# A change to a kernel

A Trainium2 kernel in raw Bass. Each change is traced through the code before it is run; then its result is given, and at the end why.

## The inputs

The reference program's inputs, by name, type and shape:

~~~text
L0_attn_u: float32 [4, 512, 128]
L0_attn_in_proj_w: float32 [560, 128]
L0_attn_conv_w: float32 [128, 1, 4]
L0_attn_conv_b: float32 [128]
L0_attn_out_proj_w: float32 [128, 144]
L0_attn_ln_g: float32 [128]
L0_attn_ln_b: float32 [128]
L0_attn_gn_g: float32 [128]
L0_attn_gn_b: float32 [128]
L0_attn_A_log: float32 [128, 16]
L0_attn_D: float32 [128]
L0_ffn_centroids: float32 [16, 128]
L0_ffn_expert_biases: float32 [16]
L0_ffn_Wr: float32 [16, 128, 128]
L0_ffn_br: float32 [16, 128]
L0_ffn_Ws: float32 [2, 128, 128]
L0_ffn_bs: float32 [2, 128]
~~~

## The kernel

This version passes the check below. Parts that the changes do not touch are left out, as marked.

~~~python
from contextlib import ExitStack
import numpy as np
import concourse.bass as bass
from concourse import mybir
F32 = mybir.dt.float32
BF16 = mybir.dt.bfloat16
ALU = mybir.AluOpType
ACT = mybir.ActivationFunctionType
AX = mybir.AxisListType.X
B, L, D = 4, 512, 128
DS, KW, GN = 16, 4, 8
E = 16
TT = L // 128
NI = D // DS
NG = D // NI
NQ = 4
SP3 = 3
RING = 2 * NQ
HALVES = (slice(0, L // 2), slice(L // 2, L))
DRING = 4
EPS = 1e-5
XP = L + KW - 1
C_ID, C_AVG, C_Y, C_S, C_B, C_G, C_END = np.cumsum([0, 128, 128, NQ * 32, 32, NQ * NI, E]).tolist()
W_DT, W_X, W_Z, W_SBC, W_CEN, W_END = np.cumsum([0] + [D] * 4 + [E]).tolist()
O_RES, O_Y, O_S, O_END = np.cumsum([0] + [D] * 3).tolist()
(V_CW, V_CB, V_LG, V_LB, V_GG, V_GB, V_D, V_BS, V_A, V_EB, V_END) = np.cumsum(
    [0, KW, 1, 1, 1, 1, 1, 1, 2, NG, E]).tolist()
def mamba_moe(nc, x, xT, const, vec, w_in, w_out, w_r, w_s, b_r, out, dt_moved, u_moved):
    with ExitStack() as ctx:
        def sb(name, shape, dt=F32):
            return ctx.enter_context(nc.sbuf_tensor(name, shape, dt))
        def pb(name):
            return ctx.enter_context(nc.psum_tensor(name, [128, L], F32))
        def sem(name):
            return ctx.enter_context(nc.semaphore(name))
# ... lines 36 to 56 left out
        def v(i, n=1):
            return vecs[:, i:i + n]
# ... lines 59 to 106 left out
        LAST_BANKS = (work, g_ps[0])
        work_b = work[:, :].bitcast(BF16)
        def bank(n, first):
            return first if isinstance(n, int) and n == 0 else work
# ... lines 111 to 126 left out
        S = {n: sem(n) for n in names}
        def cols(b):
            return bass.ts(b, L)
        def slot(b):
            return bass.ts(b % 2, L)
        def stepno(b, g):
            return b * NG + (g + 1)
        def ahead(b, g, k):
            return (b, g + k) if g + k < NG else (b + 1, g + k - NG)
        def isfirst(b):
            return isinstance(b, int) and b == 0
        def wait_apart(eng, *pairs):
            pairs = [(name, val if isinstance(val, int) else eng.compute_val(val)) for name, val in pairs]
            eng.wait_ge(S["set_dve"], 1)
            for name, val in pairs:
                eng.wait_ge(S[name], val)
# ... lines 143 to 157 left out
            def parts_out(n, src, moved, out_rdy, parts):
                for s, part in enumerate(parts):
                    wait_apart(eng, (part, n + 1))
                    eng.dma_start(moved[:, 32 * s:32 * s + 32, cols(n)], src[:, s, :]).then_inc(S[out_rdy], 16)
            def parts_in(n, dst, moved, out_rdy, rdy):
                wait_apart(eng, (out_rdy, 16 * SP3 * (n + 1)))
                eng.dma_start(dst[:, :, slot(n)], moved[:, :, cols(n)].rearrange("j r t -> r j t")).then_inc(S[rdy], 16)
            def bc_spread(n):
                wait_apart(eng, ("bc_rows_rdy", n + 1))
                for dst, lo, rdy in ((b_row, 16, "b_row_rdy"), (c_row, 48, "c_row_rdy")):
                    eng.dma_start(dst[:, slot(n)], bc_rows[lo:lo + DS, :].unsqueeze(1).to_broadcast(
                        [DS, NI, L])).then_inc(S[rdy], 16)
            def moves(n):
                if isfirst(n):
                    bc_spread(n)
                parts_out(n, dt3, dt_moved, "dt_parts_out", ("dt_hi", "dt_mid", "dt_lo"))
                if not isfirst(n):
                    bc_spread(n)
                parts_in(n, dt_parts, dt_moved, "dt_parts_out", "dt_parts_rdy")
                parts_out(n, u3, u_moved, "u_parts_out", ("u_hi", "u_mid", "u_lo"))
                parts_in(n, u_parts, u_moved, "u_parts_out", "u_parts_rdy")
            def store(b):
                wait_apart(eng, ("o3_rdy", b + 1))
                eng.dma_start(out[:, cols(b)], o3[:, :]).then_inc(S["out_done"], 16)
# ... lines 182 to 192 left out
        def _(dve):
            def inc(ins, name):
                ins.then_inc(S[name], 1)
            dve.memset(eps_t[:, :], EPS)
            dve.memset(eps2_t[:, :], EPS * EPS)
            dve.memset(one_t[:, :], 1.0)
            dve.memset(top2[:, :, :], -1.0)
            inc(dve.memset(xpad[:, :].rearrange("p (b t) -> p b t", b=B)[:, :, 0:KW - 1], 0.0), "set_dve")
            def ln_stats(k, lo, hi):
                for t in range(lo * TT, hi * TT):
                    last = dve.bn_stats(st1[:, t, :], x_tok[:, t, :])
                inc(last, "ln_stats")
                wait_apart(dve, ("ln_stats", k))
                for t in range(lo * TT, hi * TT):
                    last = dve.bn_aggr(mv1[:, t, :], st1[:, t, :])
                inc(last, "ln_mv")
            def shifts(k, lo, hi):
                tok = slice(lo * TT, hi * TT)
                dve.wait_ge(S["ln_mv"], k)
                for r, nm, rdy, done in ((r1, nm1, "ln1_rstd", "ln1_shift"), (r2, nm2, "ln2_rstd", "ln2_shift")):
                    dve.wait_ge(S[rdy], k)
                    inc(dve.scalar_tensor_tensor(nm[:, tok], mv1[:, tok, 0], -1.0, r[:, tok], ALU.mult, ALU.mult), done)
            def bc_e(t2):
                return t2[:, :].unsqueeze(2).to_broadcast([128, TT, E])
            def rt1(n):
                dve.wait_ge(S["pe_score"], n + 1)
                inc(dve.tensor_tensor(sc[:, :, :], bank(n, s_ps)[:, 0:TT * E].rearrange("p (t e) -> p t e", e=E),
                                      v(V_EB, E).unsqueeze(1).to_broadcast([128, TT, E]), ALU.add), "rt_sc")
            def rt2(n):
                dve.wait_ge(S["rt_sc"], n + 1)
                inc(dve.tensor_reduce(mx[:, :], sc[:, :, :], AX, ALU.max), "rt_mx")
            def rt3(n):
                dve.wait_ge(S["rt_mx"], n + 1)
                inc(dve.tensor_tensor(scm[:, :, :], sc[:, :, :], bc_e(mx), ALU.subtract), "rt_scm")
            def rt4(n):
                dve.wait_ge(S["rt_exp"], n + 1)
                inc(dve.tensor_reduce(sm[:, :], se[:, :, :], AX, ALU.add), "rt_sum")
            def rt5(n):
                dve.wait_ge(S["rt_sum"], n + 1)
                inc(dve.reciprocal(rs[:, :], sm[:, :]), "rt_rcp")
            def rt6(n):
                dve.wait_ge(S["rt_rcp"], n + 1)
                inc(dve.tensor_tensor(pr[:, :, :], se[:, :, :], bc_e(rs), ALU.mult), "rt_pr")
            def rt7(n):
                wait_apart(dve, ("rt_pr", n + 1))
                for t in range(TT):
                    last = dve.max(top8[:, t, :], pr[:, t, :])
                inc(last, "rt_top")
            def rt8(n):
                dve.wait_ge(S["rt_top"], n + 1)
                inc(dve.tensor_copy(top2[:, :, 0:2], top8[:, :, 0:2]), "rt_top2")
            def rt9(n):
                wait_apart(dve, ("rt_top2", n + 1))
                for t in range(TT):
                    last = dve.match_replace(rest[:, t, :], top2[:, t, :], pr[:, t, :], 0.0)
                inc(last, "rt_rest")
            def rt10(n):
                dve.wait_ge(S["rt_rest"], n + 1)
                inc(dve.tensor_tensor(gate[:, :, :], pr[:, :, :], rest[:, :, :], ALU.subtract), "rt_gate")
            def rt11(n):
                dve.wait_ge(S["rt_gate"], n + 1)
                if not isfirst(n):
                    dve.wait_ge(S["pe_gparts"], n)
                inc(dve.tensor_copy(gate3[:, :, 0, :], gate[:, :, :]), "rt_hi")
            def rt12(n):
                dve.wait_ge(S["rt_hi"], n + 1)
                inc(dve.tensor_tensor(gres[:, :, :], gate[:, :, :], gate3[:, :, 0, :], ALU.subtract), "rt_res")
            def rt13(n):
                dve.wait_ge(S["rt_res"], n + 1)
                inc(dve.tensor_copy(gate3[:, :, 1, :], gres[:, :, :]), "rt_mid")
            def rt14(n):
                dve.wait_ge(S["rt_mid"], n + 1)
                inc(dve.tensor_tensor(gate3[:, :, 2, :], gres[:, :, :], gate3[:, :, 1, :], ALU.subtract), "rt_lo")
            def conv(n, k):
                src = xpad[:, bass.ds(n * XP + k, L)]
                dve.wait_ge(S[("cv_a", "cv_b", "cv_c")[k - 1]], n + 1)
                if k == 3 and not isfirst(n):
                    dve.wait_ge(S["xc_rdy"], n)
                a, b = (cv0, cv1) if k % 2 else (cv1, cv0)
                inc(dve.scalar_tensor_tensor(b[:, :], src, v(V_CW + k), a[:, :], ALU.mult, ALU.add),
                    ("cv_b", "cv_c", "cv_rdy")[k - 1])
            def dt_lo(n):
                dve.wait_ge(S["dt_mid"], n + 1)
                inc(dve.tensor_tensor(dt3[:, 2, :], dtr[:, :], dt3[:, 1, :], ALU.subtract), "dt_lo")
            def inputs(b, g):
                dve.wait_ge(S["u_bc"], stepno(b, g))
                if g == 0:
                    dve.wait_ge(S["b_row_rdy"], 16 * (b + 1))
                if not (isfirst(b) and g < 2):
                    dve.wait_ge(S["scan_done"], stepno(b, g) - 2)
                inc(dve.tensor_tensor(dbu[:, g % 2, :], u_ps[g % 2][:, :], b_row[:, slot(b)], ALU.mult), "dbu_rdy")
            def scan(b, g):
                dve.wait_ge(S["da_rdy"], stepno(b, g))
                dve.wait_ge(S["dbu_rdy"], stepno(b, g))
                if not (isfirst(b) and g < RING):
                    dve.wait_ge(S["hc_rdy"], stepno(b, g) - RING)
                    dve.wait_ge(S["sums_done"], b * NQ + g // NQ - 1)
                inc(dve.tensor_tensor_scan(hs[:, g % RING, :], da[:, g % DRING, :], dbu[:, g % 2, :], 0.0,
                                           ALU.mult, ALU.add), "scan_done")
            def last_output():
                b, g = B - 1, NG - 1
                dve.wait_ge(S["scan_done"], stepno(b, g))
                inc(dve.tensor_tensor(hc[:, g % RING, :], hs[:, g % RING, :], c_row[:, slot(b)], ALU.mult), "last_hc_rdy")
            def gated(b, e):
                dve.wait_ge(S["g_bc"], stepno(b, e))
                if not (isfirst(b) and e < 2):
                    dve.wait_ge(S["ffn_done"], stepno(b, e) - 2)
                inc(dve.tensor_tensor(xg[:, e % 2, :], g_ps[e % 2][:, :], xn_ch[:, cols(b)], ALU.mult), "xg_rdy")
            def y_sum(b):
                dve.wait_ge(S["sums_done"], NQ * b + NQ)
                dve.wait_ge(S["xc_rdy"], b + 1)
                if not isfirst(b):
                    dve.wait_ge(S["yn_rdy"], b)
                inc(dve.scalar_tensor_tensor(yv[:, :], xc[:, slot(b)], v(V_D), y_ps[:, :], ALU.mult, ALU.add), "yv_rdy")
            def s_sum(b):
                dve.wait_ge(S["means_done"], NQ * b + NQ)
                dve.wait_ge(S["sgs_rdy"], b + 1)
                if not isfirst(b):
                    dve.wait_ge(S["pe_out"], b)
                inc(dve.tensor_tensor(sv[:, :], s_ps[:, :], sgs[:, slot(b)], ALU.mult), "sv_rdy")
            def gn1(b):
                dve.wait_ge(S["yv_rdy"], b + 1)
                inc(dve.bn_stats(gst[:, :], yv[:, :]), "gn_stats")
            def gn2(b):
                wait_apart(dve, ("gn_stats", b + 1))
                inc(dve.bn_aggr(gmv[:, :], gst[:, :]), "gn_mv")
            def gn3(b):
                dve.wait_ge(S["pe_gmu"], b + 1)
                inc(dve.tensor_copy(gm[:, :], y_ps[:, 0:2]), "gn_mu")
            def gn4(b):
                dve.wait_ge(S["gn_mu"], b + 1)
                inc(dve.tensor_tensor(dm[:, :], gmv[:, 0:1], gm[:, 0:1], ALU.subtract), "gn_dm")
                dve.wait_ge(S["gn_dm"], b + 1)
                inc(dve.tensor_tensor(dm2[:, :], dm[:, :], dm[:, :], ALU.mult), "gn_dm2")
            def gn5(b):
                dve.wait_ge(S["pe_gvar"], b + 1)
                inc(dve.tensor_tensor(gvar[:, :], y_ps[:, 0:1], gm[:, 1:2], ALU.add), "gn_var")
            def gn6(b):
                dve.wait_ge(S["gn_rstd"], b + 1)
                inc(dve.tensor_tensor(ga[:, :], gr[:, :], v(V_GG), ALU.mult), "gn_a")
                dve.wait_ge(S["gn_a"], b + 1)
                inc(dve.tensor_tensor(gma[:, :], gm[:, 0:1], ga[:, :], ALU.mult), "gn_ma")
                dve.wait_ge(S["gn_ma"], b + 1)
                inc(dve.tensor_tensor(gc[:, :], v(V_GB), gma[:, :], ALU.subtract), "gn_c")
            def y_gate(b):
                dve.wait_ge(S["yn_rdy"], b + 1)
                dve.wait_ge(S["zs_rdy"], b + 1)
                inc(dve.tensor_tensor(yg[:, :], yn[:, :], zs[:, slot(b)], ALU.mult), "yg_rdy")
            def plus_u(b):
                dve.wait_ge(S["pe_out"], b + 1)
                if not isfirst(b):
                    dve.wait_ge(S["o3_rdy"], b)
                inc(dve.tensor_tensor(o1[:, :], work[:, :], xn_ch[:, cols(b)], ALU.add), "o1_rdy")
            def sequence(b, before, after):
                n = b + 1
                for g in range(NG):
                    if g < NG - 1 or after:
                        inputs(*ahead(b, g, 1))
                    if before:
                        if g == 2:
                            s_sum(b - 1)
                        if g == 3:
                            gn1(b - 1)
                        if g == 4:
                            gn2(b - 1)
                        if g == 5:
                            gn3(b - 1)
                        if g == 6:
                            gn5(b - 1)
                        if g == 7:
                            gn6(b - 1)
                        if g == 9:
                            y_gate(b - 1)
                    if after:
                        if g == 5:
                            conv(n, 1)
                        if g == 6:
                            conv(n, 3)
                            rt1(n)
                        if g == 9:
                            dt_lo(n)
                            rt4(n)
                        if g == 10:
                            rt7(n)
                        if g == 11:
                            rt10(n)
                        if g == 12:
                            rt13(n)
                    scan(b, g)
                    if before:
                        if g == 5:
                            gn4(b - 1)
                    if after:
                        if g == 6:
                            rt2(n)
                        if g == 9:
                            rt5(n)
                        if g == 10:
                            rt8(n)
                        if g == 11:
                            rt11(n)
                        if g == 12:
                            rt14(n)
                    if not after and g == NG - 1:
                        last_output()
                    gated(b, g)
                    if before:
                        if g == 2:
                            y_sum(b - 1)
                        if g == 11:
                            plus_u(b - 1)
                    if after:
                        if g == 5:
                            conv(n, 2)
                        if g == 6:
                            rt3(n)
                        if g == 9:
                            rt6(n)
                        if g == 10:
                            rt9(n)
                        if g == 11:
                            rt12(n)
            dve.wait_ge(S["x0_in"], 16)
            ln_stats(1, 0, 1)
            dve.wait_ge(S["vec_in"], 16)
            dve.tensor_tensor(bias_sh[:, :], v(V_BS), v(V_BS + 1), ALU.add).then_inc(S["set_dve"], 1)
            dve.wait_ge(S["cst_in"], 16)
            dve.tensor_copy(sel_ch[:, :, :, :], cst[:, C_B:C_B + NQ * NI].rearrange(
                "p (q i) -> p q i", q=NQ).unsqueeze(2).to_broadcast([128, NQ, DS, NI]))
            dve.tensor_copy(ident_b[:, :], ident).then_inc(S["consts_ready"], 1)
            shifts(1, 0, 1)
            for t in range(TT):
                last = dve.tensor_scalar(xh_tok[:, t, :], x_tok[:, t, :], mv1[:, t, 0:1], r2[:, t:t + 1],
                                         ALU.subtract, ALU.mult)
            inc(last, "xh_tok_rdy")
            dve.wait_ge(S["x_in"], 16 * (B - 1))
            ln_stats(2, 1, B)
            dve.wait_ge(S["br_in"], 16)
            inc(dve.tensor_copy(br_parts[:, 0, :], br[:, :]), "br_hi")
            dve.wait_ge(S["br_hi"], 1)
            inc(dve.tensor_tensor(br_res[:, :], br[:, :], br_parts[:, 0, :], ALU.subtract), "br_left")
            dve.wait_ge(S["br_left"], 1)
            inc(dve.tensor_copy(br_parts[:, 1, :], br_res[:, :]), "br_mid")
            dve.wait_ge(S["br_mid"], 1)
            inc(dve.tensor_tensor(br_parts[:, 2, :], br_res[:, :], br_parts[:, 1, :], ALU.subtract), "br_lo")
            dve.tensor_copy(sel_ex[:, :, :], cst[0:SP3 * E, C_G:C_G + E].unsqueeze(2).to_broadcast(
                [SP3 * E, E, 128])).then_inc(S["consts_ready"], 1)
            dve.wait_ge(S["ws_in"], 16)
            dve.tensor_tensor(wsum[:, :], ws[:, 0, :], ws[:, 1, :], ALU.add).then_inc(S["set_dve"], 1)
            dve.wait_ge(S["set_dve"], 3)
            dve.scalar_tensor_tensor(wsum[:, :], wsum[:, :], 0.5, ident, ALU.mult, ALU.add).then_inc(
                S["consts_ready"], 1)
            dve.tensor_scalar(bias_sh[:, :], bias_sh[:, :], 0.5, None, ALU.mult).then_inc(S["set_dve"], 1)
            conv(0, 1)
            conv(0, 2)
            conv(0, 3)
            rt1(0)
            dve.wait_ge(S["sp_pos"], 1)
            dve.wait_ge(S["sp_ln"], 1)
            inc(dve.tensor_tensor(dtv[:, :], spp[:, :], sp[:, :], ALU.add), "dtv_rdy")
            rt2(0)
            dve.wait_ge(S["dtv_rdy"], 1)
            inc(dve.tensor_copy(dt3[:, 0, :], dtv[:, :]), "dt_hi")
            rt3(0)
            dve.wait_ge(S["sx_rdy"], 1)
            inc(dve.tensor_tensor(xc[:, 0:L], cv1[:, :], sxv, ALU.mult), "xc_rdy")
            rt4(0)
            dve.wait_ge(S["xc_rdy"], 1)
            inc(dve.tensor_tensor(uv[:, :], dtv[:, :], xc[:, 0:L], ALU.mult), "uv_rdy")
            rt5(0)
            dve.wait_ge(S["uv_rdy"], 1)
            inc(dve.tensor_copy(u3[:, 0, :], uv[:, :]), "u_hi")
            rt6(0)
            dve.wait_ge(S["u_hi"], 1)
            inc(dve.tensor_tensor(ur[:, :], uv[:, :], u3[:, 0, :], ALU.subtract), "u_res")
            rt7(0)
            dt_lo(0)
            dve.wait_ge(S["u_res"], 1)
            inc(dve.tensor_copy(u3[:, 1, :], ur[:, :]), "u_mid")
            rt8(0)
            dve.wait_ge(S["u_mid"], 1)
            inc(dve.tensor_tensor(u3[:, 2, :], ur[:, :], u3[:, 1, :], ALU.subtract), "u_lo")
            for rt in (rt9, rt10, rt11, rt12, rt13, rt14):
                rt(0)
            shifts(2, 1, B)
            inputs(0, 0)
            sequence(0, False, True)
            with dve.Fori(1, B - 1) as b:
                sequence(b, True, True)
            sequence(B - 1, True, False)
            b = B - 1
            for piece in (y_sum, gn1, gn2, s_sum, gn3, gn4, gn5, gn6):
                piece(b)
            dve.wait_ge(S["gn_c"], b + 1)
            inc(dve.tensor_scalar(yn[:, :], yv[:, :], ga[:, :], gc[:, :], ALU.mult, ALU.add), "yn_rdy")
            y_gate(b)
            dve.wait_ge(S["gf_rdy"], b + 1)
            dve.wait_ge(S["out_done"], 16 * b)
            for k, (ps, half) in enumerate(zip(LAST_BANKS, HALVES)):
                dve.wait_ge(S["pe_out"], b + 1 + k)
                inc(dve.tensor_tensor(o3[:, half], ps[:, half], gf[:, half], ALU.mult), "o2_rdy")
                dve.wait_ge(S["o2_rdy"], b + 1 + k)
                dve.wait_ge(S["rest_rdy"], 1)
                inc(dve.tensor_tensor(o3[:, half], o3[:, half], o1[:, half], ALU.add), "o3_rdy")
        @block.scalar
        def _(act):
            def go(name, dst, src, func, **kw):
                act.activation(dst, src, func, **kw).then_inc(S[name], 1)
            def sigmoid(part, n, names, t, src):
                if part == 0:
                    go(names[0], t, src, ACT.Exp, scale=-1.0)
                elif part == 1:
                    act.wait_ge(S[names[0]], n + 1)
                    go(names[1], t, t, ACT.Ln, bias=one_t[:, :])
                else:
                    act.wait_ge(S[names[1]], n + 1)
                    go(names[2], src, t, ACT.Exp, scale=-1.0)
            def rstd(n, need, mid, done, var, t):
                act.wait_ge(S[need], n + 1)
                go(mid, t, var, ACT.Ln, bias=eps_t[:, :])
                act.wait_ge(S[mid], n + 1)
                go(done, t, t, ACT.Exp, scale=-0.5)
            def normed(dst, n, r, nm, done):
                for t in range(TT):
                    tok = bass.ds(n * TT + t, 1)
                    ins = act.activation(dst[:, t, :], x_tok[:, n * TT + t, :], ACT.Identity,
                                         scale=r[:, tok], bias=nm[:, tok])
                ins.then_inc(S[done], 1)
            def ln1(n):
                act.wait_ge(S["ln1_shift"], 1 if isfirst(n) else 2)
                if not isfirst(n):
                    act.wait_ge(S["pe_xn"], n)
                normed(xn_tok, n, r1, nm1, "xn_tok_rdy")
            def ln2(n):
                act.wait_ge(S["ln2_shift"], 1 if isfirst(n) else 2)
                if not isfirst(n):
                    act.wait_ge(S["pe_h"], n)
                normed(xh_tok, n, r2, nm2, "xh_tok_rdy")
            def xn_out(n):
                act.wait_ge(S["pe_xn"], n + 1)
                act.activation(xn_now[:, :], work[:, :], ACT.Copy)
                go("xn_ch_rdy", xn_ch[:, cols(n)], work[:, :], ACT.Copy)
            def h_out(n):
                act.wait_ge(S["pe_h"], n + 1)
                go("h_ch_rdy", h_ch[:, cols(n)], bank(n, g_ps[0])[:, :], ACT.Identity, scale=v(V_LG), bias=v(V_LB))
            def sp_1(n):
                act.wait_ge(S["pe_dt"], n + 1)
                if not isfirst(n):
                    act.wait_ge(S["dtv_rdy"], n)
                go("sp_pos", spp[:, :], bank(n, da_ps)[:, :], ACT.Relu)
                go("sp_abs", sp[:, :], bank(n, da_ps)[:, :], ACT.Abs)
            def sp_2(n):
                act.wait_ge(S["sp_abs"], n + 1)
                go("sp_exp", sp[:, :], sp[:, :], ACT.Exp, scale=-1.0)
            def sp_3(n):
                act.wait_ge(S["sp_exp"], n + 1)
                go("sp_ln", sp[:, :], sp[:, :], ACT.Ln, bias=one_t[:, :])
            def x_out(n):
                act.wait_ge(S["pe_x"], n + 1)
                act.wait_ge(S["set_dve"], 1)
                go("xpad_rdy", xpad[:, bass.ds(n * XP + KW - 1, L)], bank(n, u_ps[0])[:, :], ACT.Copy)
            def conv_0(n):
                act.wait_ge(S["xpad_rdy"], n + 1)
                if not isfirst(n):
                    act.wait_ge(S["cv_c"], n)
                go("cv_a", cv0[:, :], xpad[:, bass.ds(n * XP, L)], ACT.Identity, scale=v(V_CW), bias=v(V_CB))
            def f_out(b):
                act.wait_ge(S["ffn_done"], stepno(b, E - 1))
                act.wait_ge(S["set_dve"], 4)
                if not isfirst(b):
                    act.wait_ge(S["gf_rdy"], b)
                go("fv_rdy", fv[:, :], f_ps[:, :], ACT.Identity, bias=bias_sh[:, :])
            SX = ("sx_e", "sx_l", "sx_rdy")
            def sx(part, n):
                if part == 0:
                    act.wait_ge(S["cv_rdy"], n + 1)
                    if not isfirst(n):
                        act.wait_ge(S["xc_rdy"], n)
                sigmoid(part, n, SX, sxv, cv1[:, :] if part == 0 else sxv)
            def zl_out(n):
                act.wait_ge(S["pe_z"], n + 1)
                if not isfirst(n):
                    act.wait_ge(S["zs_rdy"], n)
                go("zl_rdy", zl[:, :], work[:, :], ACT.Copy)
            def szp(part, n):
                if part == 0:
                    act.wait_ge(S["zl_rdy"], n + 1)
                sigmoid(part, n, ("sz_e", "sz_l", "sz_rdy"), szv, zl[:, :] if part == 0 else szv)
            def sgp(part, n):
                if part == 0:
                    act.wait_ge(S["pe_sg"], n + 1)
                sigmoid(part, n, ("sg_e", "sg_l", "sgs_rdy"), sgv, bank(n, y_ps)[:, :] if part == 0 else sgs[:, slot(n)])
            def sfp(part, b):
                if part == 0:
                    act.wait_ge(S["fv_rdy"], b + 1)
                    if not isfirst(b):
                        act.wait_ge(S["gf_rdy"], b)
                sigmoid(part, b, ("sf_e", "sf_l", "sf_rdy"), sfv, fv[:, :] if part == 0 else sfv)
            def bc_out(n):
                act.wait_ge(S["pe_sg"], n + 1)
                if not isfirst(n):
                    act.wait_ge(S["b_row_rdy"], 16 * n)
                    act.wait_ge(S["c_row_rdy"], 16 * n)
                go("bc_rows_rdy", bc_rows[:, :], bank(n, y_ps)[0:64, :], ACT.Copy)
            def part_hi(n, need, done, src, dst, moved):
                act.wait_ge(S[need], n + 1)
                if not isfirst(n):
                    act.wait_ge(S[moved], 16 * SP3 * n)
                go(done, dst[:, 0, :], src[:, :], ACT.Copy)
            def part_mid(n, need, done, src, dst):
                act.wait_ge(S[need], n + 1)
                go(done, dst[:, 1, :], src[:, :], ACT.Copy)
            def rt_exp(n):
                act.wait_ge(S["rt_scm"], n + 1)
                go("rt_exp", se[:, :, :], scm[:, :, :], ACT.Exp)
            def g_parts_out(n):
                act.wait_ge(S["pe_gparts"], n + 1)
                go("g_parts_rdy", g_parts[:, slot(n)], work_b[0:SP3 * E, 0:L], ACT.Copy)
            def decay(b, g):
                act.wait_ge(S["dt_bc"], stepno(b, g))
                if not (isfirst(b) and g < DRING):
                    act.wait_ge(S["scan_done"], stepno(b, g) - DRING)
                go("da_rdy", da[:, g % DRING, :], da_ps[:, :], ACT.Exp, scale=a_neg[:, g:g + 1])
            def gn_apply(b):
                act.wait_ge(S["gn_c"], b + 1)
                act.wait_ge(S["yv_rdy"], b + 1)
                if not isfirst(b):
                    act.wait_ge(S["yg_rdy"], b)
                go("yn_rdy", yn[:, :], yv[:, :], ACT.Identity, scale=ga[:, :], bias=gc[:, :])
            def hi_dt(n):
                part_hi(n, "dtv_rdy", "dt_hi", dtv, dt3, "dt_parts_out")
            def hi_u(n):
                part_hi(n, "uv_rdy", "u_hi", uv, u3, "u_parts_out")
            def mid_dt(n):
                part_mid(n, "dt_res", "dt_mid", dtr, dt3)
            def mid_u(n):
                part_mid(n, "u_res", "u_mid", ur, u3)
            def ln_rstd(k, lo, hi):
                tok = slice(lo * TT, hi * TT)
                act.wait_ge(S["ln_mv"], k)
                go("ln1_log", r1[:, tok], mv1[:, tok, 1], ACT.Ln, bias=eps_t[:, :])
                go("ln2_log", r2[:, tok], mv1[:, tok, 1], ACT.Ln, scale=1.0 + EPS, bias=eps2_t[:, :])
                act.wait_ge(S["ln1_log"], k)
                go("ln1_rstd", r1[:, tok], r1[:, tok], ACT.Exp, scale=-0.5)
                act.wait_ge(S["ln2_log"], k)
                go("ln2_rstd", r2[:, tok], r2[:, tok], ACT.Exp, scale=-0.5)
# ... lines 639 to 734 left out
            def tt(name, dst, a, b, op):
                pool.tensor_tensor(dst, a, b, op).then_inc(S[name], 1)
            def outputs(b, g):
                waits = [("scan_done", stepno(b, g))]
                if g == 0:
                    waits.append(("c_row_rdy", 16 * (b + 1)))
                if not (isfirst(b) and g < RING):
                    waits.append(("sums_done", b * NQ + g // NQ - 1))
                wait_apart(pool, *waits)
                tt("hc_rdy", hc[:, g % RING, :], hs[:, g % RING, :], c_row[:, slot(b)], ALU.mult)
            def softplus(n):
                wait_apart(pool, ("sp_pos", n + 1), ("sp_ln", n + 1),
                           *([] if isfirst(n) else [("u_lo", n)]))
                tt("dtv_rdy", dtv[:, :], spp[:, :], sp[:, :], ALU.add)
            def dt_split(n):
                pool.wait_ge(S["dt_hi"], n + 1)
                tt("dt_res", dtr[:, :], dtv[:, :], dt3[:, 0, :], ALU.subtract)
            def u_split(n, k):
                pool.wait_ge(S[("u_hi", "u_mid")[k]], n + 1)
                if k == 0:
                    tt("u_res", ur[:, :], uv[:, :], u3[:, 0, :], ALU.subtract)
                else:
                    tt("u_lo", u3[:, 2, :], ur[:, :], u3[:, 1, :], ALU.subtract)
            def x_silu(n):
                wait_apart(pool, ("sx_rdy", n + 1), ("cv_rdy", n + 1))
                tt("xc_rdy", xc[:, slot(n)], cv1[:, :], sxv, ALU.mult)
            def x_dt(n):
                wait_apart(pool, ("xc_rdy", n + 1), ("dtv_rdy", n + 1))
                tt("uv_rdy", uv[:, :], dtv[:, :], xc[:, slot(n)], ALU.mult)
            def z_silu(n):
                wait_apart(pool, ("sz_rdy", n + 1))
                tt("zs_rdy", zs[:, slot(n)], zl[:, :], szv, ALU.mult)
            def f_silu(b):
                pool.wait_ge(S["sf_rdy"], b + 1)
                if not isfirst(b):
                    pool.wait_ge(S["o2_rdy"], b)
                tt("gf_rdy", gf[:, :], fv[:, :], sfv, ALU.mult)
            def times_g(b):
                pool.wait_ge(S["o1_rdy"], b + 1)
                pool.wait_ge(S["gf_rdy"], b + 1)
                tt("o2_rdy", o1[:, :], o1[:, :], gf[:, :], ALU.mult)
            def plus_x(b):
                wait_apart(pool, ("o2_rdy", b + 1), ("xch_in", 16),
                           *([] if isfirst(b) else [("out_done", 16 * b)]))
                tt("o3_rdy", o3[:, :], o1[:, :], x_ch[:, cols(b)], ALU.add)
            def sequence(b, before, after):
                n = b + 1
                for g in range(NG):
                    if g < NG - 1 or after:
                        outputs(b, g)
                    if before:
                        if g == 3:
                            f_silu(b - 1)
                        if g == 12:
                            times_g(b - 1)
                        if g == 14:
                            plus_x(b - 1)
                    if g == 5:
                        z_silu(b)
                    if after:
                        if g == 4:
                            softplus(n)
                        if g == 6:
                            dt_split(n)
                            x_silu(n)
                        if g == 7:
                            x_dt(n)
                        if g == 8:
                            u_split(n, 0)
                        if g == 9:
                            u_split(n, 1)
            dt_split(0)
            sequence(0, False, True)
            with pool.Fori(1, B - 1) as b:
                sequence(b, True, True)
            sequence(B - 1, True, False)
            f_silu(B - 1)
            b = B - 1
            pool.wait_ge(S["gf_rdy"], b + 1)
            pool.wait_ge(S["o3_rdy"], b)
            tt("gfx_rdy", o1[:, :], xn_ch[:, cols(b)], gf[:, :], ALU.mult)
            pool.wait_ge(S["gfx_rdy"], 1)
            tt("rest_rdy", o1[:, :], o1[:, :], x_ch[:, cols(b)], ALU.add)
        @block.tensor
        def _(pe):
            def flip(n, src, rdy, after, done, first=work):
                pe.wait_ge(S[rdy], n + 1)
                after()
                for t in range(TT):
                    mm = pe.transpose(bank(n, first)[:, t * 128:(t + 1) * 128], src[:, t, :], ident)
                mm.then_inc(S[done], 1)
            def project(n, w, after, done, first=work):
                after()
                pe.matmul(bank(n, first)[:, :], win[:, w:w + D], h_ch[:, cols(n)], start=True, stop=True).then_inc(S[done], 1)
            def last(name, count):
                def wait():
                    pe.wait_ge(S[name], count)
                return wait
            def nothing():
                pass
            def scores(n, after):
                after()
                for t in range(TT):
                    mm = pe.matmul(bank(n, s_ps)[:, t * E:(t + 1) * E], xn_now[:, t * 128:(t + 1) * 128],
                                   win[:, W_CEN:W_CEN + E], start=True, stop=True)
                mm.then_inc(S["pe_score"], 1)
            def gate_parts(n, after):
                wait_apart(pe, ("rt_lo", n + 1))
                after()
                for t in range(TT):
                    mm = pe.transpose(work_b[0:SP3 * E, t * 128:(t + 1) * 128],
                                      gate3[:, t, :, :].rearrange("p s e -> p (s e)"), ident_b[:, :])
                mm.then_inc(S["pe_gparts"], 1)
            def spread(b, g, ps, parts, now):
                q, j = divmod(g, NQ)
                if isfirst(b) and g < NQ:
                    for s in range(SP3):
                        mm = pe.matmul(ps, sel_ch[32 * j:32 * j + 32, q, :, :].rearrange("p n i -> p (n i)"),
                                       now[32 * j:32 * j + 32, s, :], start=(s == 0), stop=(s == SP3 - 1))
                    return mm
                return pe.matmul(ps, sel_ch[0:SP3 * 32, q, :, :].rearrange("p n i -> p (n i)"),
                                 parts[:, j, slot(b)], start=True, stop=True)
            def spread_dt(b, g):
                if isfirst(b):
                    if g == 0:
                        pe.wait_ge(S["dt_mid"], 1)
                        pe.wait_ge(S["dt_lo"], 1)
                    if g == NQ:
                        pe.wait_ge(S["dt_parts_rdy"], 16)
                elif g == 0:
                    pe.wait_ge(S["dt_parts_rdy"], 16 * (b + 1))
                if not (isfirst(b) and g < 1):
                    pe.wait_ge(S["da_rdy"], stepno(b, g) - 1)
                spread(b, g, da_ps[:, :], dt_parts, dt3).then_inc(S["dt_bc"], 1)
            def spread_u(b, g):
                if isfirst(b):
                    if g == 0:
                        pe.wait_ge(S["u_mid"], 1)
                        pe.wait_ge(S["u_lo"], 1)
                    if g == NQ:
                        pe.wait_ge(S["u_parts_rdy"], 16)
                elif g == 0:
                    pe.wait_ge(S["u_parts_rdy"], 16 * (b + 1))
                if not (isfirst(b) and g < 2):
                    pe.wait_ge(S["dbu_rdy"], stepno(b, g) - 2)
                spread(b, g, u_ps[g % 2][:, :], u_parts, u3).then_inc(S["u_bc"], 1)
            def spread_gate(b, e):
                wait_apart(pe, *([("g_parts_rdy", b + 1)] if e == 0 else []),
                           *([] if isfirst(b) and e < 1 else [("xg_rdy", stepno(b, e) - 1)]))
                pe.matmul(g_ps[e % 2][:, :], sel_ex[:, e, :], g_parts[:, slot(b)], start=True, stop=True).then_inc(S["g_bc"], 1)
            def expert(b, e):
                pe.wait_ge(S["xg_rdy"], stepno(b, e))
                mm = pe.matmul(f_ps[:, :], wr[:, e, :], xg[:, e % 2, :], start=False, stop=(e == E - 1))
                mm.then_inc(S["ffn_done"], 1)
            def shared_tokens(b):
                if not isfirst(b):
                    pe.wait_ge(S["fv_rdy"], b)
                pe.matmul(f_ps[:, :], wsum[:, :], xn_ch[:, cols(b)], start=True, stop=False)
            def gated_biases(b):
                if isfirst(b):
                    pe.wait_ge(S["br_lo"], 1)
                for k in range(SP3):
                    pe.matmul(f_ps[:, :], br_parts[:, k, :], g_parts[:, slot(b)], start=False, stop=False)
            def state_mean(b, q):
                pe.wait_ge(S["scan_done"], b * NG + NQ * (q + 1))
                if q == 0 and not isfirst(b):
                    pe.wait_ge(S["sv_rdy"], b)
                for j in range(NQ):
                    tile = slice(32 * j, 32 * j + 32)
                    mm = pe.matmul(s_ps[tile, :], sel_s, hs[:, (NQ * q + j) % RING, :],
                                   start=(q == 0), stop=(q == NQ - 1))
                mm.then_inc(S["means_done"], 1)
            def state_sum(b, q):
                if not isinstance(b, int) or (b, q) != (B - 1, NQ - 1):
                    pe.wait_ge(S["hc_rdy"], b * NG + NQ * (q + 1))
                else:
                    pe.wait_ge(S["hc_rdy"], B * NG - 1)
                    pe.wait_ge(S["last_hc_rdy"], 1)
                if q == 0 and not isfirst(b):
                    pe.wait_ge(S["gn_var"], b)
                for j in range(NQ):
                    tile = slice(32 * j, 32 * j + 32)
                    mm = pe.matmul(y_ps[tile, :], sel_y[:, q, :], hc[:, (NQ * q + j) % RING, :],
                                   start=(q == 0), stop=(q == NQ - 1))
                mm.then_inc(S["sums_done"], 1)
            def gn_mean(b):
                pe.wait_ge(S["gn_mv"], b + 1)
                pe.matmul(y_ps[:, 0:2], g_avg, gmv[:, :], start=True, stop=True).then_inc(S["pe_gmu"], 1)
            def gn_spread(b):
                pe.wait_ge(S["gn_mu"], b + 1)
                pe.wait_ge(S["gn_dm2"], b + 1)
                pe.matmul(y_ps[:, 0:1], g_avg, dm2[:, :], start=True, stop=True).then_inc(S["pe_gvar"], 1)
            def out_res(b, after):
                after()
                if isfirst(b):
                    pe.wait_ge(S["wout_in"], 16)
                pe.matmul(work[:, :], wout[:, O_RES:O_RES + D], h_ch[:, cols(b)], start=True, stop=False)
            def out_s(b):
                pe.wait_ge(S["sv_rdy"], b + 1)
                pe.matmul(work[:, :], wout[:, O_S:O_S + D], sv[:, :], start=False, stop=False)
            def out_y(b):
                pe.wait_ge(S["yg_rdy"], b + 1)
                pe.matmul(work[:, :], wout[:, O_Y:O_Y + D], yg[:, :], start=False, stop=True).then_inc(S["pe_out"], 1)
            def sequence(b, before, after):
                n = b + 1
                for g in range(NG):
                    if g < NG - 2 or after:
                        spread_u(*ahead(b, g, 2))
                    if g < NG - 2 or after:
                        spread_dt(*ahead(b, g, 2))
                    if before and g == 0:
                        expert(b - 1, E - 1)
                    if g == 1:
                        if before:
                            state_sum(b - 1, NQ - 1)
                        if not isfirst(b):
                            shared_tokens(b)
                    if g == 2:
                        gated_biases(b)
                    if g >= 1:
                        expert(b, g - 1)
                    if before and g == 0:
                        state_mean(b - 1, NQ - 1)
                    if g in (5, 8, 13):
                        state_mean(b, (5, 8, 13).index(g))
                    if g in (7, 11, 14):
                        state_sum(b, (7, 11, 14).index(g))
                    if after and g == 1:
                        flip(n, xn_tok, "xn_tok_rdy", last("zl_rdy", 1) if isfirst(b) else last("g_parts_rdy", n), "pe_xn")
                    if after and g == 2:
                        flip(n, xh_tok, "xh_tok_rdy", last("xn_ch_rdy", n + 1), "pe_h")
                    if after and g == 3:
                        project(n, W_X, last("h_ch_rdy", n + 1), "pe_x")
                    if before and g == 4:
                        gn_mean(b - 1)
                    if after and g == 4:
                        project(n, W_DT, last("xpad_rdy", n + 1), "pe_dt")
                    if before and g == 5:
                        gn_spread(b - 1)
                    if after and g == 5:
                        scores(n, last("sp_abs", n + 1))
                    if after and g == 6:
                        project(n, W_SBC, last("rt_sc", n + 1), "pe_sg")
                    if before and g == 8:
                        out_res(b - 1, last("sg_e", n + 1) if after else last("g_parts_rdy", b + 1))
                    if before and g == 9:
                        out_s(b - 1)
                    if before and g == 10:
                        out_y(b - 1)
                    if after and g == 12:
                        project(n, W_Z, last("o1_rdy", b) if before else last("sg_e", n + 1), "pe_z")
                    if after and g == 13:
                        gate_parts(n, last("zl_rdy", n + 1))
                    if g < NG - 1 or after:
                        spread_gate(*ahead(b, g, 1))
            def keep_clock(matmuls):
                for _ in range(matmuls):
                    pe.matmul(g_ps[0][:, :], ident_b[:, :], sel_ch[:, :, :, :].rearrange("p q n i -> p (q n i)"),
                              start=True, stop=True)
            pe.wait_ge(S["cst_in"], 16)
            pe.wait_ge(S["consts_ready"], 1)
            keep_clock(4)
            flip(0, xn_tok, "xn_tok_rdy", nothing, "pe_xn")
            flip(0, xh_tok, "xh_tok_rdy", nothing, "pe_h", g_ps[0])
            pe.wait_ge(S["win_in"], 16)
            project(0, W_X, last("h_ch_rdy", 1), "pe_x", u_ps[0])
            project(0, W_DT, nothing, "pe_dt", da_ps)
            scores(0, last("xn_ch_rdy", 1))
            project(0, W_SBC, nothing, "pe_sg", y_ps)
            pe.wait_ge(S["consts_ready"], 3)
            pe.wait_ge(S["wr_in"], 16)
            shared_tokens(0)
            project(0, W_Z, last("xn_ch_rdy", 1), "pe_z")
            keep_clock(20)
            spread_dt(0, 0)
            keep_clock(3)
            spread_u(0, 0)
            spread_u(0, 1)
            gate_parts(0, last("zl_rdy", 1))
            spread_dt(0, 1)
            spread_gate(0, 0)
            sequence(0, False, True)
            with pe.Fori(1, B - 1) as b:
                sequence(b, True, True)
            sequence(B - 1, True, False)
            state_sum(B - 1, NQ - 1)
            expert(B - 1, E - 1)
            state_mean(B - 1, NQ - 1)
            b = B - 1
            pe.wait_ge(S["o1_rdy"], b)
            pe.wait_ge(S["xg_rdy"], stepno(b, E - 1))
            for ps, half in zip(LAST_BANKS, HALVES):
                pe.matmul(ps[:, half], wout[:, O_RES:O_RES + D], h_ch[:, b * L:][:, half], start=True, stop=False)
            gn_mean(b)
            pe.wait_ge(S["sv_rdy"], B)
            for ps, half in zip(LAST_BANKS, HALVES):
                pe.matmul(ps[:, half], wout[:, O_S:O_S + D], sv[:, half], start=False, stop=False)
            gn_spread(b)
            pe.wait_ge(S["yg_rdy"], B)
            for ps, half in zip(LAST_BANKS, HALVES):
                pe.matmul(ps[:, half], wout[:, O_Y:O_Y + D], yg[:, half], start=False, stop=True).then_inc(
                    S["pe_out"], 1)
def kernel(**inputs):
    import concourse.bacc as bacc
    from concourse.bass_utils import run_bass_kernel_spmd
    a = {k: np.asarray(val) for k, val in inputs.items()}
    x = np.ascontiguousarray(a["L0_attn_u"])
    def f(v):
        return np.asarray(v, np.float32)
    p = np.arange(128)
    const = np.zeros((128, C_END), np.float32)
    const[:, C_ID:C_ID + 128] = np.eye(128)
    const[:, C_AVG:C_AVG + 128] = (p[:, None] // DS == p[None, :] // DS) / (D // GN)
    for q in range(NQ):
        const[p, C_Y + 32 * q + NI * q + p % NI] = 1.0
        for s in range(NQ):
            for i in range(NI):
                const[32 * s + NI * q + i, C_B + NI * q + i] = 1.0
    const[p, C_S + p // NI] = 1.0 / D
    for s in range(SP3):
        const[E * s + np.arange(E), C_G + np.arange(E)] = 1.0
    w = a["L0_attn_in_proj_w"].T
    parts = {name: w[:, lo:hi] for name, lo, hi in (
        ("x", 0, D), ("z", D, 2 * D), ("dt", 2 * D, 3 * D), ("res", 3 * D, 4 * D),
        ("b", 4 * D, 4 * D + DS), ("c", 4 * D + DS, 4 * D + 2 * DS), ("sg", 4 * D + 2 * DS, 4 * D + 3 * DS))}
    sg_tiles = np.zeros((D, NQ, 32), np.float32)
    sg_tiles[:, :, 0:DS] = parts["sg"][:, None, :]
    sg_tiles[:, 0, DS:] = parts["b"]
    sg_tiles[:, 1, DS:] = parts["c"]
    w_in = np.concatenate([parts["dt"], parts["x"], parts["z"], sg_tiles.reshape(D, D), a["L0_ffn_centroids"].T], 1)
    wo = a["L0_attn_out_proj_w"].T
    wos = np.zeros((NQ, 32, D), np.float32)
    wos[:, 0:DS, :] = wo[None, D:D + DS, :]
    w_out = np.concatenate([parts["res"], wo[0:D], wos.reshape(D, D)], 1)
    a_rows = a["L0_attn_A_log"].reshape(NQ, NQ, NI, DS).transpose(3, 2, 1, 0).reshape(128, NG)
    vec = np.concatenate([
        a["L0_attn_conv_w"][:, 0, :], *[a["L0_attn_" + k][:, None] for k in
                                        ("conv_b", "ln_g", "ln_b", "gn_g", "gn_b", "D")],
        a["L0_ffn_bs"].T, a_rows, np.broadcast_to(a["L0_ffn_expert_biases"], (128, E))], 1)
    arrays = {
        "x": x, "xT": x.reshape(B * L, D).T, "const": const, "vec": vec, "w_in": w_in, "w_out": w_out,
        "w_r": a["L0_ffn_Wr"].transpose(2, 0, 1), "w_s": a["L0_ffn_Ws"].transpose(2, 0, 1), "b_r": np.tile(a["L0_ffn_br"], (SP3, 1)),
    }
    arrays = {k: np.ascontiguousarray(val) for k, val in arrays.items()}
    nc = bacc.Bacc("TRN2", target_bir_lowering=False, num_devices=1)
    args = [nc.dram_tensor(f"in_{k}", val.shape, mybir.dt.from_np(val.dtype), kind="ExternalInput").ap()
            for k, val in arrays.items()]
    args.append(nc.dram_tensor("out_ch", (D, B * L), F32, kind="ExternalOutput").ap())
    args += [nc.dram_tensor(name, (NQ, SP3 * 32, B * L), BF16, kind="Internal").ap() for name in ("dt_moved", "u_moved")]
    mamba_moe(nc, *args)
    r = run_bass_kernel_spmd(nc, [{f"in_{k}": val for k, val in arrays.items()}], core_ids=[0])
    return np.ascontiguousarray(r.results[0]["out_ch"].T.reshape(B, L, D))
~~~

## The check

Each version is built for the chip and then run in the instruction-level simulator with its race detector on. The run must end, and the outputs must be finite and agree with the reference within bounds. A version can fail by a data race, a semaphore race, a deadlock, NaN or inf, wrong values, a read of memory that it has not written, or a refusal by the build. The simulator fills memory that was never written with NaN and refuses most reads of bytes that still belong to an earlier tile.

## Change 1, to the kernel above

~~~diff
--- before.py
+++ after.py
@@ -361,11 +361,9 @@
                             gn5(b - 1)
                         if g == 7:
                             gn6(b - 1)
-                        if g == 9:
-                            y_gate(b - 1)
                     if after:
                         if g == 5:
-                            conv(n, 1)
+                            conv(n, 2)
                         if g == 6:
                             conv(n, 3)
                             rt1(n)
@@ -399,6 +397,8 @@
                     if before:
                         if g == 2:
                             y_sum(b - 1)
+                        if g == 9:
+                            y_gate(b - 1)
                         if g == 11:
                             plus_u(b - 1)
                     if after:
@@ -949,7 +949,7 @@
                             state_sum(b - 1, NQ - 1)
                         if not isfirst(b):
                             shared_tokens(b)
-                    if g == 2:
+                    if g == 3:
                         gated_biases(b)
                     if g >= 1:
                         expert(b, g - 1)
@@ -1005,9 +1005,9 @@
             pe.wait_ge(S["wr_in"], 16)
             shared_tokens(0)
             project(0, W_Z, last("xn_ch_rdy", 1), "pe_z")
-            keep_clock(20)
+            keep_clock(22)
             spread_dt(0, 0)
-            keep_clock(3)
+            keep_clock(4)
             spread_u(0, 0)
             spread_u(0, 1)
             gate_parts(0, last("zl_rdy", 1))
~~~

### Trace

1. The diff, hunk by hunk.
   - Hunk 1 (Vector `sequence`, before `scan`): removes `y_gate(b - 1)` at g == 9, and turns `conv(n, 1)` at g == 5 into `conv(n, 2)`. It touches `yg`, `yn`, `zs`, `cv0`, `cv1`, `xpad`, and semaphores `yg_rdy`, `cv_a`, `cv_b`, `cv_c`.
   - Hunk 2: puts `y_gate(b - 1)` after `gated(b, g)` at g == 9.
   - Hunk 3 (Tensor `sequence`): `gated_biases(b)` goes from g == 2 to g == 3; bank `f_ps`.
   - Hunk 4: `keep_clock` counts 20 to 22 and 3 to 4; bank `g_ps[0]`.

2. What does `conv(n, k)` wait on and signal? The wait is `S[("cv_a", "cv_b", "cv_c")[k - 1]]` at n + 1, and the increment goes to `("cv_b", "cv_c", "cv_rdy")[k - 1]`. So k = 1 waits on `cv_a` and raises `cv_b`; k = 2 waits on `cv_b` and raises `cv_c`; k = 3 waits on `cv_c` and raises `cv_rdy`.

3. Which conv calls remain in the Vector stream? The prologue has `conv(0, 1)`, `conv(0, 2)`, `conv(0, 3)`. Those leave `cv_b` = 1, `cv_c` = 1, `cv_rdy` = 1. In `sequence` the block after `gated` still has `if g == 5: conv(n, 2)`, which the diff does not touch. A trip at g == 5 now has `conv(n, 2)`, `scan(b, 5)`, `gated(b, 5)`, `conv(n, 2)`; g == 6 has `conv(n, 3)`. No `conv(n, 1)` is left for n >= 1.

4. First trip: `sequence(0, False, True)`, n = 1. At g = 0 to 4 the Vector engine runs `inputs(0, 1)` to `inputs(0, 5)`, `scan(0, 0)` to `scan(0, 4)` and `gated(0, 0)` to `gated(0, 4)`. At g = 5 it issues `inputs(0, 6)` and then `conv(1, 2)`, whose first line is `wait_ge(S["cv_b"], 2)`. The value is 1.

5. Can another instruction raise `cv_b` to 2? On the Scalar engine `conv_0(n)` raises `cv_a`, and `go` names in the printed code never include `cv_b`. The Pool helpers raise `dtv_rdy`, `xc_rdy` and so on, not `cv_b`. The Tensor code raises none of the cv names. The only printed producer is `conv(., 1)`, which after the prologue is never issued. The Scalar engine's `sequence` is left out, but its printed helper for the convolution is `conv_0` alone. The second `conv(n, 2)` needs the same value and stands later in the same queue, so it cannot help either.

6. What follows from the stall? The Vector queue holds at `conv(1, 2)`, ahead of `scan(0, 5)`. `scan_done` stays at 5. Pool's `outputs(0, 5)` waits for `scan_done` >= 6. `state_mean(0, 1)` on the Tensor engine waits for 8. `decay` waits on `scan_done` with `DRING` = 4, so it stops as well. Every engine ends in a wait, and `store(0)` needs `o3_rdy` = 1, which needs this chain.

7. Does anything fail before that point? Take `keep_clock` first: 22 plus 4 matmuls write `g_ps[0]` with start=True. The earlier reader of that bank is `h_out(0)`, closed by `project(0, W_X, last("h_ch_rdy", 1), ...)` which the Tensor queue passed. The next user, `spread_gate(0, 0)`, follows on the same queue, where matmuls complete in program order according to the Trainium skill's TensorE page. `sel_ch` and `ident_b` were waited for by `consts_ready` >= 1.

8. Is `gated_biases(0)` at g == 3 a fault? It now comes after `expert(0, 1)` and before `expert(0, 2)`. `shared_tokens` gave start=True once, and the three bias matmuls use start=False on `f_ps`, so the sum has the same terms. `g_parts[:, slot(0)]` was ready for `spread_gate(0, 0)`, which waits on `g_parts_rdy`, and `br_lo` is still waited for. `shared_tokens(b)` at g == 1 still precedes it for b >= 1. This place holds.

9. Does the moved `y_gate` make a cycle? It would first run at b = 1, g = 9, after `gated(1, 9)`. That needs `g_bc` from `spread_gate(1, 9)`, issued at the Tensor engine's g = 8, before `out_y(0)` at g = 10 waits on `yg_rdy`. `scan(1, 9)` needs `spread_dt` issued at g = 7. `y_gate` keeps its own waits on `yn_rdy` and `zs_rdy`. No cycle arises, though the stall comes earlier anyway.

10. Weighing: the doubled `conv(n, 2)` and missing `conv(n, 1)` leave `cv_b` at 1 against a wait for 2, on every schedule, in the first `sequence`. The other three edits are harmless, and no race or bad read precedes the stall. The forecast is that the run will stop with all engines waiting.

Verdict before the run: it deadlocks (chance of passing: 1 in 100).

### Result

The version deadlocked.

~~~text
DeadlockException: Deadlock detected!
simulate(): machine quiescent with 21 timeline(s) still parked — deadlock:
  The program has branches, so an instruction said to be still to come may never run.
  Core 0: DVE is stuck at I-394 (TensorScalarPtr, kernel.py:272): cv_b (Sem159) is 1 and must be >= 2. Everything found on this core that adds to it has run; DVE I-280 (TensorScalarPtr, kernel.py:272) is the last in program order.
  Core 0: ACT is stuck at I-1314 (EventSemaphore, just before kernel.py:500): dt_bc (Sem192) is 8 and must be >= 9. PE I-2294 (Matmult, kernel.py:855) would add 1, but comes 2 instructions after I-2290, where PE is stuck; 39 more instructions would add to it.
  Core 0: PE is stuck at I-2290 (Matmult, kernel.py:884): xg_rdy (Sem202
~~~

## Trying a fix

Steps 3 to 5 found this fault: the Vector engine (DVE) is stuck because `cv_b` is 1 and must be >= 2. The repair must issue `conv(n, 1)` before the surviving `conv(n, 2)`; its original place at g == 5 keeps it behind `cv_a`.

~~~diff
--- before.py
+++ after.py
@@ -364,5 +364,5 @@
                     if after:
                         if g == 5:
-                            conv(n, 2)
+                            conv(n, 1)
                         if g == 6:
                             conv(n, 3)
~~~

Each trip again issues `conv(n, 1)`, `conv(n, 2)` and `conv(n, 3)` once, so `cv_b`, `cv_c` and `cv_rdy` each rise by one in turn. The later `y_gate`, the later `gated_biases` and the added `keep_clock` matmuls stay. The main risk is a race or cycle that these hid beyond the first trip, perhaps through left-out Scalar lines; `y_gate` still precedes what `out_y` needs, and `f_ps` keeps queue order, so a pass is likely. Chance of passing: 95 in 100.

The patched version passed the check.

The run confirms that `cv_b` gets its increment for each later n and that no second fault fails the check; the patched version was not run on a chip. The patch cures the fault and gives up the `conv(n, 2)` that the change put ahead of `scan`. Putting `conv(n, 1)` directly in front of that call and dropping the later `conv(n, 2)` would keep it, but was not run. The other three edits passed together; no run tested one alone.

## Why change 1 failed

The rule comes from the code: a wait for a count that the increments still to come cannot reach never ends. Before the change, `conv(n, 1)` before `scan` and `conv(n, 2)` after `gated` at g == 5, then `conv(n, 3)` at g == 6, gave each of the three semaphores one increment per n, in queue order. A chip would hang too, since the count is short on every schedule; not run there.

The trace in hindsight. The forecast before the first run was right. Steps 2 to 5 decided it, and the message confirms that no adder remains.

Step 6 is false in part. "`decay` waits on `scan_done` with `DRING` = 4, so it stops as well" names the wrong wait: `decay(0, 8)` needs `scan_done` >= 9 - 4 = 5, which is met, and the message shows the Scalar engine held on `dt_bc`. The `state_mean(0, 1)` wait for 8 is real but stands at g == 8. The Tensor engine stops on `xg_rdy` before that, which fits `spread_gate(0, 6)` at g == 5, ahead of the ninth `spread_dt`.

Step 5 left the Scalar `sequence` open; the message closes that doubt. The pass supports steps 7 to 9 in the simulator, since those edits remain in the patched version.

To carry over. When a call in a chain of numbered pieces is changed or moved, list every call of each piece per trip and check that each semaphore the chain waits on or raises still gets the increments that its waits count, here one per trip, and, where the increment and the wait are on the same queue, that the increment comes first.
